# A change to a kernel

A Trainium2 kernel in raw Bass. Each change is traced through the code before it is run; then its result is given, and at the end why.

## The inputs

The reference program's inputs, by name, type and shape:

~~~text
x: float32 [32, 128, 128]
ctx_1024: float32 [32, 128, 128]
L0_attn_Wq: float32 [128, 1024]
L0_attn_Wk: float32 [128, 1024]
L0_attn_Wv: float32 [128, 1024]
L0_attn_Wo: float32 [1024, 128]
L0_attn_betas: float32 [1, 16, 1, 64]
L0_xattn_Wq: float32 [128, 128]
L0_xattn_Wk: float32 [128, 128]
L0_xattn_Wv: float32 [128, 128]
L0_ffn_Wg: float32 [128, 8]
L0_ffn_bg: float32 [8]
L0_ffn_W1: float32 [8, 128, 512]
L0_ffn_b1: float32 [8, 512]
L0_ffn_W2: float32 [8, 512, 128]
L0_ffn_b2: float32 [8, 128]
~~~

## The kernel

This version passes the check below. Parts that the changes do not touch are left out, as marked.

~~~python
from contextlib import ExitStack
import numpy as np
import concourse.bass as bass
from concourse import mybir
F32 = mybir.dt.float32
F32R = mybir.dt.float32r
U32 = mybir.dt.uint32
ALU = mybir.AluOpType
ACT = mybir.ActivationFunctionType
X = mybir.AxisListType.X
P = 128
B = 32
D = 128
H = 16
SEG = 2
L = 64
DK = 64
C = 16
J = L // H
HF = C * DK
BANK = 512
EPS = 1e-5
SM_SCALE = 1.0 / np.sqrt(DK)
E = 8
HID = 512
FT = HID // P
G = 4
# ... lines 28 to 33 stand in the diff
    head, seg = (tok % L) // J, tok // L
    z_sum = np.concatenate([(head[:, None] == np.arange(odd, L // J, 2)[None, :]) & (seg[:, None] <= 1 - n)
                            for odd in range(2) for n in range(2)], axis=1).astype(np.float32)
    half = D // 2
    scale_vec = (np.arange(0, D, 2, dtype=np.float32) + np.float32(0.4 * D)) / np.float32(1.4 * D)
    pos = np.arange(P, dtype=np.float32)
    scale = scale_vec[None, :] ** (pos / np.float32(512.0))[:, None]
    freqs = np.float32(1.0) / np.float32(10000.0) ** (np.arange(half, dtype=np.float32) / np.float32(half))
    ang = pos[:, None] * freqs[None, :]
    sin, cos = np.sin(ang), np.cos(ang)
    tabs = []
    for s in (scale, np.float32(1.0) / scale):
        for t in (cos, sin):
            tabs.append(np.repeat(t * s, 2, axis=-1).T)
    diff = pos[None, :] - pos[:, None]
    decay = np.where(diff >= 0, np.float32(0.96875) ** np.maximum(diff, 0), 0.0)
    def row(values):
        return np.tile(np.asarray(values, np.float32).reshape(1, -1), (P, 1))
    iota = row(np.arange(E))
    not_below = (tok[:, None] < tok[None, :]).astype(np.float32) - 1.0
    ones = np.ones((P, P), np.float32)
    tile_at = row(P * np.arange(NT))
    first = row(np.tile(np.arange(B) > 0, E))
# ... lines 57 to 70 stand in the diff
def run_steps(eng, step, n, peeled=1):
    for i in range(peeled):
        step(i, 0, True, i > 0)
        step(i, 1, True, True)
    with eng.Fori(peeled, n // 2) as i:
        step(i, 0, True, True)
        step(i, 1, True, True)
# ... lines 78 to 91 stand in the diff
    with eng.Fori(2, n // 2) as i:
        step(2 * i, 0)
        step(2 * i + 1, 1)
    for t in range(n, n + skew):
        step(t, t % 2)
def is_live(t, back, n):
    return not isinstance(t, int) or back <= t < n + back
def is_step(t, *values):
    return isinstance(t, int) and t in values
def norm_act(act, n, ready, sq_ready):
    act.wait_ge(ready, 3)
    act.activation(n["dev"][:, :], n["var"][:, :], ACT.Sqrt).then_inc(sq_ready, 1)
def norm_dve(dve, stats, n, ready, sq_ready):
    mean, var, rstd, tmp = (n[k][:, :] for k in ("mean", "var", "rstd", "tmp"))
    def col(c):
        return stats[:, :, c:c + 1].rearrange("p b o -> p (b o)")
    dve.tensor_tensor(mean, col(1), col(4), ALU.add)
    dve.tensor_tensor(tmp, col(1), col(4), ALU.subtract)
    dve.tensor_tensor(var, col(2), col(5), ALU.add).then_inc(ready, 1)
    dve.wait_ge(ready, 1)
    dve.tensor_scalar(mean, mean, 0.5, None, ALU.mult)
    dve.tensor_scalar(var, var, 1.0 / D, EPS, ALU.mult, ALU.add)
    dve.scalar_tensor_tensor(rstd, tmp, 0.25, tmp, ALU.mult, ALU.mult).then_inc(ready, 1)
    dve.wait_ge(ready, 2)
    dve.tensor_tensor(var, var, rstd, ALU.add).then_inc(ready, 1)
    dve.wait_ge(sq_ready, 1)
    dve.reciprocal(rstd, n["dev"][:, :]).then_inc(ready, 1)
    dve.wait_ge(ready, 4)
    dve.tensor_tensor(tmp, rstd, rstd, ALU.mult).then_inc(ready, 1)
    dve.wait_ge(ready, 5)
    dve.tensor_tensor(tmp, tmp, var, ALU.mult).then_inc(ready, 1)
    dve.wait_ge(ready, 6)
    dve.tensor_scalar(tmp, tmp, -0.5, 1.5, ALU.mult, ALU.add).then_inc(ready, 1)
    dve.wait_ge(ready, 7)
    dve.tensor_tensor(rstd, rstd, tmp, ALU.mult).then_inc(ready, 1)
    dve.wait_ge(ready, 8)
# ... lines 128 to 131 left out
def attention_phase(nc, consts, const, r_all, stats, x, Wq, Wk, Wv, Wo, betas, scratch_qv, scratch_z):
    with ExitStack() as ctx:
        def sb(name, shape):
            return ctx.enter_context(nc.sbuf_tensor(name, shape, F32))
        def sem(name):
            return ctx.enter_context(nc.semaphore(name))
        def cst(name):
            return const[:, CONST_AT[name][0]:CONST_AT[name][1]]
        w_k, w_q, w_v = (ctx.enter_context(nc.sbuf_tensor(n, [P, 2, HF], F32R)) for n in ("w_k", "w_q", "w_v"))
        w_o = sb("w_o", [P, C // 2, D])
        xT = ctx.enter_context(nc.sbuf_tensor("xT", [P, B + 1, 2, P], F32R))
# ... lines 143 to 166 left out
        banks = [ctx.enter_context(nc.psum_tensor(f"bank{i}", [P, BANK], F32)) for i in range(6)]
        proj_bank, turn_bank, score_bank = banks[0:2], banks[2:4], banks[4:6]
# ... lines 169 to 171 left out
        XL = 4
        x_loaded = [sem(f"x_loaded{i}") for i in range(XL)]
# ... lines 174 to 187 left out
        turned, qkT_evac, swap_loaded = sem("turned"), sem("qkT_evac"), sem("swap_loaded")
# ... lines 189 to 202 left out
        block = ctx.enter_context(nc.Block())
        @block.sync
        def _(sp):
            ident = slice(*CONST_AT["ident"])
# ... lines 207 to 244 left out
        def _(pool):
# ... lines 246 to 287 left out
            def step(t, p):
                if is_live(t, 2, B):
                    ungated_v(t - 2)
                    normal_q(t - 2)
                    normal_p(t - 2, 0)
                    normal_p(t - 2, 1)
                if is_live(t, 1, B):
                    sum_k(t - 1)
                if is_live(t, 0, B):
                    stage_x(t + 1, 1 - p)
            run_skewed(pool, step, B, 2)
        @block.tensor
        def _(pe):
# ... lines 301 to 660 left out
def retention_phase(nc, const, r_all, stats, ctx_in, Wq, Wk, Wv, preload):
    with ExitStack() as ctx:
        def sb(name, shape):
            return ctx.enter_context(nc.sbuf_tensor(name, shape, F32))
        def sem(name):
            return ctx.enter_context(nc.semaphore(name))
        def cst(name):
            return const[:, CONST_AT[name][0]:CONST_AT[name][1]]
# ... lines 669 to 672 left out
        norm = {n: sb("r_" + n, [P, B]) for n in ("mean", "var", "dev", "rstd", "tmp")}
# ... lines 674 to 685 left out
        dev_in, dev_out = sem("dev_in"), sem("dev_out")
# ... lines 687 to 690 left out
        projected, scaled, qh_ready, kh_ready = sem("projected"), sem("scaled"), sem("qh_ready"), sem("kh_ready")
        v_done, v_evac = sem("v_done"), sem("rv_evac")
        scored, decayed = sem("r_scored"), sem("decayed")
        out_done, r_ready, bn_done, stats_done = sem("out_done"), sem("r_ready"), sem("bn_done"), sem("stats_done")
        block = ctx.enter_context(nc.Block())
        @block.sync
        def _(sp):
            sp.dma_start(wq[:, :], Wq).then_inc(w_loaded, 16)
            sp.dma_start(wk[:, :], Wk).then_inc(w_loaded, 16)
            sp.dma_start(wv[:, :], Wv).then_inc(w_loaded, 16)
            def step(half, p, one, two):
                t = 2 * half + p
                if one:
                    if not is_step(t, 0, 1):
                        sp.wait_ge(cx_turned, t - 1)
                    sp.dma_start(cx[p][:, :, :], ctx_in[bass.ds(G * t, G)].rearrange("b p d -> p b d")).then_inc(cx_loaded[p], 16)
            run_steps(sp, step, NG)
            for target, source in preload:
                sp.dma_start(target, source).then_inc(preloaded, 16)
            sp.wait_ge(preloaded, 16 * len(preload))
        @block.gpsimd
        def _(pool):
            def step(half, p, one, two):
                t = 2 * half + p
                if one:
                    pool.wait_ge(x1_ready, t + 1)
                    pool.tensor_copy(r_all[:, bass.ds(G * t, G), :], x1[p][:, :, :]).then_inc(x1_kept, 1)
                    pool.wait_ge(scaled, 4 * t + 2)
                    if not is_step(t, 0, 1):
                        pool.wait_ge(scored, t - 1)
                    pool.tensor_tensor(qh[p][:, :, :], q_cos[:, :, :], q_sin[:, :, :], ALU.add).then_inc(qh_ready, 1)
                    pool.wait_ge(scaled, 4 * t + 4)
                    pool.tensor_tensor(kh[p][:, :, :], k_cos[:, :, :], k_sin[:, :, :], ALU.add).then_inc(kh_ready, 1)
            run_steps(pool, step, NG)
        @block.tensor
        def _(pe):
# ... lines 727 to 777 left out
        def _(act):
            norm_act(act, norm, dev_in, dev_out)
            def step(half, p, one, two):
                t = 2 * half + p
                if one:
                    act.wait_ge(cx_turned, t + 1)
                    if not is_step(t, 0):
                        act.wait_ge(v_done, t)
                    act.activation(cxT[:, :, :], bank["cxt"][:, :].rearrange("p (g t) -> p g t", g=G), ACT.Copy).then_inc(cxT_evac, 1)
                    act.wait_ge(x1_turned, t + 1)
                    act.activation(x1T[:, :, :], bank["x1t"][:, :].rearrange("p (g t) -> p g t", g=G), ACT.Copy).then_inc(x1T_evac, 1)
                    act.wait_ge(v_done, t + 1)
                    if not is_step(t, 0, 1):
                        act.wait_ge(out_done, t - 1)
                    act.activation(vh[p][:, :, :], bank["x1t"][:, :].rearrange("p (g t) -> p g t", g=G), ACT.Copy).then_inc(v_evac, 1)
            run_steps(act, step, NG)
        @block.vector
        def _(dve):
            norm_dve(dve, stats, norm, dev_in, dev_out)
            dve.wait_ge(w_loaded, 48)
            for w, rot in ((wq, wq_rot), (wk, wk_rot)):
                pairs = w[:, :].rearrange("p (i two) -> p i two", two=2)
                turned = rot[:, :].rearrange("p (i two) -> p i two", two=2)
                dve.tensor_scalar(turned[:, :, 0:1], pairs[:, :, 1:2], -1.0, None, ALU.mult).then_inc(rot_ready, 1)
                dve.tensor_copy(turned[:, :, 1:2], pairs[:, :, 0:1]).then_inc(rot_ready, 1)
            def residual(w):
# ... lines 804 to 806 left out
                dve.tensor_tensor(rb, bank["out"][:, :].rearrange("p (g t) -> p g t", g=G), rb, ALU.add).then_inc(r_ready, 1)
# ... lines 808 to 812 left out
            def step(half, p, one, two):
# ... lines 814 to 826 left out
                if two:
# ... lines 828 to 830 left out
                    dve.tensor_tensor(sc[:, :, :], bank["score"][:, :].rearrange("p (g t) -> p g t", g=G), four(cst("decay")),
                                      ALU.mult).then_inc(decayed, 1)
                if one:
                    for n, (name, table, dst) in enumerate((("q", "qcos", q_cos), ("qr", "qsin", q_sin),
# ... lines 835 to 838 left out
                        dve.tensor_tensor(dst[:, :, :], bank[name][:, :].rearrange("p (g t) -> p g t", g=G), four(cst(table)),
                                          ALU.mult).then_inc(scaled, 1)
            run_steps(dve, step, NG)
            residual(NG - 1)
def gate_phase(nc, const, r_all, x2_row, stats, top, tile_expert, token_of, row_to, biases, Wg, bg, b1, x2_rows):
    with ExitStack() as ctx:
        def sb(name, shape):
            return ctx.enter_context(nc.sbuf_tensor(name, shape, F32))
        def sem(name):
            return ctx.enter_context(nc.semaphore(name))
        def cst(name):
            return const[:, CONST_AT[name][0]:CONST_AT[name][1]]
        wg, bg_rep = sb("wg", [P, E]), sb("bg_rep", [P, E])
        norm = {n: sb("g_" + n, [P, B]) for n in ("mean", "var", "dev", "rstd", "tmp")}
        x2 = [sb(f"x2_{i}", [P, G, D]) for i in range(2)]
        x2T = [sb(f"x2T_{i}", [P, G, P]) for i in range(2)]
        logits, ex, hot = (sb(n, [P, B, E]) for n in ("logits", "ex", "hot"))
        total, index = (sb(n, [P, B]) for n in ("total", "index"))
# ... lines 857 to 860 left out
        after, expert_f = sb("after", [P, NT, E - 1]), sb("expert_f", [P, NT])
        row_of, place_f = sb("row_of", [P, E, B]), sb("place_f", [P, B])
        place, tile_u, row_u = (ctx.enter_context(nc.sbuf_tensor(n, [P, B], U32)) for n in ("place", "tile_u", "row_u"))
        in_row, in_tile = (ctx.enter_context(nc.sbuf_tensor(n, s, F32R)) for n, s in (("in_row", [P, B, P]), ("in_tile", [P, B, 2, NT])))
        at_tile = sb("at_tile", [P, B, NT])
        empty, token_at = sb("empty", [P, NT]), sb("token_at", [P, NT])
        list_bank = ctx.enter_context(nc.psum_tensor("list_bank", [P, BANK], F32))
        b1_bank = ctx.enter_context(nc.psum_tensor("b1_bank", [P, BANK], F32))
        rank_bank = ctx.enter_context(nc.psum_tensor("rank_bank", [P, 2, E, B], F32))
        turn = [ctx.enter_context(nc.psum_tensor(f"g_turn{i}", [P, BANK], F32)) for i in range(2)]
        logit_bank = [ctx.enter_context(nc.psum_tensor(f"g_logit{i}", [P, BANK], F32)) for i in range(2)]
        w_loaded, dev_in, dev_out = sem("g_w_loaded"), sem("g_dev_in"), sem("g_dev_out")
        x2_ready, x2_turned, x2T_evac, x2_kept = sem("x2_ready"), sem("x2_turned"), sem("x2T_evac"), sem("x2_kept")
        gated, logit_ready = sem("gated"), sem("logit_ready")
# ... lines 875 to 881 stand in the diff
        def by_expert(t):
            return t.rearrange("p b e -> p e b")
        @block.sync
        def _(sp):
# ... lines 886 to 896 stand in the diff
            pe.transpose(b1_bank[:, 0:E * FT], b1_rows[:, :], cst("ident")[0:E * FT, 0:E * FT]).then_inc(b1_turned, 1)
            def step(half, p, one, two):
                t = 2 * half + p
                u = t - 1
                q = 1 - p
                if one:
                    pe.wait_ge(x2_ready, t + 1)
                    if not is_step(t, 0, 1):
                        pe.wait_ge(x2T_evac, t - 1)
                    for i in range(G):
                        last = pe.transpose(turn[p][:, i * P:(i + 1) * P], x2[p][:, i, :], cst("ident"))
                    last.then_inc(x2_turned, 1)
                if two:
                    pe.wait_ge(x2T_evac, u + 1)
                    if not one:
                        pe.wait_ge(logit_ready, u - 1)
                    for i in range(G):
                        last = pe.matmul(logit_bank[q][:, i * E:(i + 1) * E], x2T[q][:, i, :], wg[:, :], start=True, stop=True)
                    last.then_inc(gated, 1)
# ... lines 916 to 918 left out
            pe.matmul(rank_bank[:, 0, :, :], cst("not_below"), by_expert(hot[:, :, :]), start=True, stop=True).then_inc(ranked, 1)
            for b in range(B):
# ... lines 921 to 925 left out
                last = pe.matmul(list_bank[:, 0:2 * NT], in_row[:, b, :], in_tile[:, b, :, :].rearrange("p o t -> p (o t)"), start=(b == 0), stop=(b == B - 1))
            last.then_inc(listed, 1)
        @block.scalar
        def _(act):
            norm_act(act, norm, dev_in, dev_out)
            def step(half, p, one, two):
                t = 2 * half + p
                if one:
                    act.wait_ge(x2_turned, t + 1)
                    if not is_step(t, 0, 1):
                        act.wait_ge(gated, t - 1)
                    act.activation(x2T[p][:, :, :], turn[p][:, :].rearrange("p (g t) -> p g t", g=G), ACT.Copy).then_inc(x2T_evac, 1)
# ... lines 938 to 943 stand in the diff
                act.activation(in_tile[:, half_b, 1, :], at_tile[:, half_b, :], ACT.Copy, scale=cst("token")).then_inc(token_ready, 1)
        @block.gpsimd
        def _(pool):
            def step(half, p, one, two):
# ... lines 948 to 954 stand in the diff
                dims = [P, B // 2, NT]
                pool.wait_ge(placed, i + 1)
                pool.tensor_tensor(in_tile[:, half_b, 0, :], at_tile[:, half_b, :],
                                   cst("batch")[:, half_b].unsqueeze(2).to_broadcast(dims), ALU.mult).then_inc(in_tile_ready, 1)
        @block.vector
        def _(dve):
            norm_dve(dve, stats, norm, dev_in, dev_out)
            dve.wait_ge(w_loaded, 48)
            dve.wait_ge(b1_turned, 1)
            dve.tensor_copy(biases[:, :, 0:FT], b1_bank[:, 0:E * FT].rearrange("p (e f) -> p e f", f=FT)).then_inc(b1_kept, 1)
            def add_bias(w, p):
                dve.wait_ge(gated, w + 1)
                dve.tensor_tensor(logits[:, bass.ds(G * w, G), :], logit_bank[p][:, 0:G * E].rearrange("p (g e) -> p g e", e=E),
                                  bg_rep[:, :].unsqueeze(1).to_broadcast([P, G, E]), ALU.add).then_inc(logit_ready, 1)
            def step(half, p, one, two):
                t = 2 * half + p
                if one:
                    if not is_step(t, 0, 1):
                        dve.wait_ge(x2_turned, t - 1)
                        dve.wait_ge(x2_kept, t - 1)
                    for i in range(G):
                        b = G * t + i
                        last = dve.tensor_scalar(x2[p][:, i, :], r_all[:, bass.ds(b, 1), :].rearrange("p o d -> p (o d)"),
                                                 norm["mean"][:, bass.ds(b, 1)], norm["rstd"][:, bass.ds(b, 1)], ALU.subtract, ALU.mult)
                    last.then_inc(x2_ready, 1)
                if not is_step(t, 0, 1):
                    add_bias(t - 2, p)
            run_steps(dve, step, NG)
            add_bias(NG - 1, (NG - 1) % 2)
            def bc(t):
                return t[:, :].unsqueeze(2).to_broadcast([P, B, E])
            iota = cst("iota").unsqueeze(1).to_broadcast([P, B, E])
            dve.wait_ge(logit_ready, NG)
            dve.tensor_reduce(top[:, :], logits[:, :, :], X, ALU.max).then_inc(done, 1)
            dve.wait_ge(done, 1)
            dve.tensor_tensor(hot[:, :, :], logits[:, :, :], bc(top), ALU.is_equal).then_inc(done, 1)
            dve.wait_ge(done, 2)
            dve.scalar_tensor_tensor(hot[:, :, :], hot[:, :, :], -float(E), iota, ALU.mult, ALU.add).then_inc(done, 1)
            dve.wait_ge(done, 3)
            dve.tensor_reduce(index[:, :], hot[:, :, :], X, ALU.min).then_inc(done, 1)
# ... lines 995 to 1026 stand in the diff
                    dims = [P, B // 2, NT]
                    dve.tensor_tensor(at_tile[:, s, :], cst("tile_at").unsqueeze(1).to_broadcast(dims),
                                      tile_u[:, s].unsqueeze(2).to_broadcast(dims), ALU.is_equal).then_inc(placed, 1)
# ... lines 1030 to 1055 stand in the diff
        def sem(name):
            return ctx.enter_context(nc.semaphore(name))
        def cst(name):
            return const[:, CONST_AT[name][0]:CONST_AT[name][1]]
        def two(name, shape):
            return [sb(f"{name}{i}", shape) for i in range(2)]
# ... lines 1062 to 1077 stand in the diff
        @block.sync
        def _(sp):
            def step(t, k, i):
                if not is_step(t, NT):
# ... lines 1082 to 1106 stand in the diff
            def turn(t, k, i):
# ... lines 1108 to 1114 stand in the diff
                one, two = not is_step(t, NT), not is_step(t, 0)
# ... lines 1116 to 1142 stand in the diff
                act.wait_ge(hid, 2 * t + part + 1)
                if part == 0 and not is_step(t, 0, 1):
                    act.wait_ge(y_done, t - 1)
# ... lines 1146 to 1157 stand in the diff
                dve.wait_ge(turned, t + 1)
# ... lines 1159 to 1247 stand in the diff
        r_all = ctx.enter_context(nc.sbuf_tensor("r_all", [P, B, D], F32))
# ... lines 1249 to 1256 stand in the diff
        top = ctx.enter_context(nc.sbuf_tensor("top", [P, B], F32))
        tile_expert, token_of, row_to = (ctx.enter_context(nc.sbuf_tensor(n, [P, NT], U32)) for n in ("tile_expert", "token_of", "row_to"))
# ... lines 1259 to 1268 stand in the diff
def kernel(**inputs):
    import numpy as _np
    import concourse.bacc as _bacc
    from concourse import mybir as _mybir
    from concourse.bass_utils import run_bass_kernel_spmd as _run
    nc = _bacc.Bacc("TRN2", target_bir_lowering=False, num_devices=1)
    arrays, args = {}, []
    for name in _NAMES:
        a = _np.ascontiguousarray(inputs[name])
        arrays[f"in_{name}_dram"] = a
        args.append(nc.dram_tensor(f"in_{name}_dram", a.shape, _mybir.dt.from_np(a.dtype), kind="ExternalInput").ap())
# ... lines 1280 to 1286 left out
~~~

## The check

Each version is built for the chip and then run in the instruction-level simulator with its race detector on. The run must end, and the outputs must be finite and agree with the reference within bounds. A version can fail by a data race, a semaphore race, a deadlock, NaN or inf, wrong values, a read of memory that it has not written, or a refusal by the build. The simulator fills memory that was never written with NaN and refuses most reads of bytes that still belong to an earlier tile.

## Change 1, to the kernel above

~~~diff
--- before.py
+++ after.py
@@ -28,6 +28,10 @@
 NG = B // G
 NT = B + E - 1
 WHOLE = 0xFFFFFF80
+EMPTY = 2.0 * P * B
+RING = 8
+LAG = 15
+ROOT = float(0x5F3759DF)
 def shape_constants():
     ident = np.eye(P, dtype=np.float32)
     tok = np.arange(P)
@@ -57,14 +61,13 @@
     batch = row(np.arange(B) + 1)
     token = tok[:, None].astype(np.float32)
     lane = row(np.arange(P))
-    spare_row = P * B + tok[:, None] + P * np.arange(NT)[None, :]
-    cols = [ident, z_sum] + tabs + [decay, iota, not_below, ones, tile_at, first, batch, token, spare_row, lane]
+    cols = [ident, z_sum] + tabs + [decay, iota, not_below, ones, tile_at, first, batch, token, lane]
     return np.ascontiguousarray(np.concatenate(cols, axis=1).astype(np.float32))
 CONST_AT = {}
 _at = 0
 for _n, _w in (("ident", P), ("z_sum", SEG * H), ("qcos", P), ("qsin", P), ("kcos", P), ("ksin", P),
                ("decay", P), ("iota", E), ("not_below", P), ("ones", P),
-               ("tile_at", NT), ("first", E * B), ("batch", B), ("token", 1), ("spare_row", NT), ("lane", P)):
+               ("tile_at", NT), ("first", E * B), ("batch", B), ("token", 1), ("lane", P)):
     CONST_AT[_n] = (_at, _at + _w)
     _at += _w
 NCONST = _at
@@ -78,14 +81,14 @@
     if n % 2:
         step(n // 2, 0, True, True)
     step(n // 2, n % 2, False, True)
-def run_fours(eng, step, n):
-    for t in range(4):
-        step(t, t, 0)
-    with eng.Fori(1, n // 4) as i:
-        for k in range(4):
-            step(4 * i + k, k, i)
-    for t in range(n - n % 4, n + 1):
-        step(t, t % 4, t // 4)
+def run_tiles(eng, step):
+    for t in range(2 * RING):
+        step(t, t % RING, t // RING)
+    with eng.Fori(2, NT // RING) as i:
+        for k in range(RING):
+            step(RING * i + k, k, i)
+    for t in range(NT - NT % RING, NT + 1):
+        step(t, t % RING, t // RING)
 def run_skewed(eng, step, n, skew):
     for t in range(4):
         step(t, t % 2)
@@ -875,7 +878,7 @@
         done, exp_done = sem("gate_done"), sem("gate_exp")
         b1_turned, b1_kept = sem("b1_turned"), sem("b1_kept")
         hot_ready, shifted, ranked, placed = sem("hot_ready"), sem("g_shifted"), sem("ranked"), sem("placed")
-        x2_stored = sem("x2_stored")
+        x2_stored, top_ready, top_kept = sem("x2_stored"), sem("top_ready"), sem("top_kept")
         in_row_ready, in_tile_ready, listed = sem("in_row_ready"), sem("in_tile_ready"), sem("listed")
         token_ready = sem("token_ready")
         block = ctx.enter_context(nc.Block())
@@ -886,11 +889,10 @@
             sp.dma_start(wg[:, :], Wg).then_inc(w_loaded, 16)
             sp.dma_start(bg_rep[:, :], bg.rearrange("(o e) -> o e", o=1).to_broadcast([P, E])).then_inc(w_loaded, 16)
             sp.dma_start(b1_rows[:, :], b1.rearrange("e (f p) -> (e f) p", p=P)).then_inc(w_loaded, 16)
-            for g in range(NG):
-                sp.wait_ge(x2_kept, g + 1)
-                sp.dma_start(x2_rows[G * g * P:(G * g + G) * P, :].rearrange("(b p) d -> p b d", p=P),
-                             x2_row[:, G * g:G * g + G, :]).then_inc(x2_stored, 16)
-            sp.wait_ge(x2_stored, 16 * NG)
+            sp.wait_ge(x2_kept, NG)
+            sp.wait_ge(top_kept, 1)
+            sp.dma_start(x2_rows.rearrange("(b p) d -> p b d", p=P), x2_row[:, :, :]).then_inc(x2_stored, 16)
+            sp.wait_ge(x2_stored, 16)
         @block.tensor
         def _(pe):
             pe.wait_ge(w_loaded, 48)
@@ -938,6 +940,8 @@
             run_steps(act, step, NG)
             act.wait_ge(shifted, 1)
             act.activation(ex[:, :, :], logits[:, :, :], ACT.Exp).then_inc(exp_done, 1)
+            act.wait_ge(top_ready, 1)
+            act.activation(x2_row[:, :, D:].rearrange("p b o -> p (b o)"), top[:, :], ACT.Copy).then_inc(top_kept, 1)
             for i in range(2):
                 half_b = slice(i * B // 2, (i + 1) * B // 2)
                 act.wait_ge(placed, i + 1)
@@ -948,7 +952,7 @@
                 t = 2 * half + p
                 if one:
                     pool.wait_ge(x2_ready, t + 1)
-                    pool.tensor_copy(x2_row[:, bass.ds(G * t, G), :], x2[p][:, :, :]).then_inc(x2_kept, 1)
+                    pool.tensor_copy(x2_row[:, bass.ds(G * t, G), 0:D], x2[p][:, :, :]).then_inc(x2_kept, 1)
             run_steps(pool, step, NG)
             for i in range(2):
                 half_b = slice(i * B // 2, (i + 1) * B // 2)
@@ -995,32 +999,36 @@
             dve.wait_ge(done, 4)
             dve.scalar_tensor_tensor(hot[:, :, :], iota, -float(E), bc(index), ALU.add, ALU.is_equal).then_inc(hot_ready, 1)
             dve.tensor_tensor(logits[:, :, :], logits[:, :, :], bc(top), ALU.subtract).then_inc(shifted, 1)
+            dve.wait_ge(exp_done, 1)
+            dve.tensor_reduce(total[:, :], ex[:, :, :], X, ALU.add).then_inc(done, 1)
+            dve.wait_ge(done, 5)
+            dve.reciprocal(top[:, :], total[:, :]).then_inc(top_ready, 1)
             dve.wait_ge(ranked, 1)
             dve.tensor_tensor_scan(upto_batch[:, :, :].rearrange("p e b -> p (e b)"), cst("first"),
                                    rank_bank[:, 1, :, :].rearrange("p e b -> p (e b)"), 0.0, ALU.mult, ALU.add).then_inc(done, 1)
-            dve.wait_ge(done, 5)
+            dve.wait_ge(done, 6)
             last_of = upto_batch[:, :, B - 1:].rearrange("p e o -> p (e o)")
             dve.tensor_scalar(padded[:, :], last_of, P - 1.0, None, ALU.add).then_inc(done, 1)
             dve.tensor_tensor(row_of[:, :, :], upto_batch[:, :, :], rank_bank[:, 0, :, :], ALU.add).then_inc(done, 1)
-            dve.wait_ge(done, 6)
+            dve.wait_ge(done, 7)
             dve.tensor_scalar(tiles[:, :], padded[:, :], WHOLE, None, ALU.bitwise_and).then_inc(done, 1)
-            dve.wait_ge(done, 8)
+            dve.wait_ge(done, 9)
             dve.tensor_tensor_scan(tile_end[:, :], cst("ones")[:, 0:E], tiles[:, :], 0.0, ALU.mult, ALU.add).then_inc(done, 1)
-            dve.wait_ge(done, 9)
+            dve.wait_ge(done, 10)
             dve.tensor_tensor(tile_start[:, :], tile_end[:, :], tiles[:, :], ALU.subtract).then_inc(done, 1)
-            dve.wait_ge(done, 10)
+            dve.wait_ge(done, 11)
             dve.tensor_tensor(row_of[:, :, :], row_of[:, :, :], tile_start[:, :].unsqueeze(2).to_broadcast([P, E, B]),
                               ALU.add).then_inc(done, 1)
-            dve.wait_ge(done, 11)
+            dve.wait_ge(done, 12)
             dve.tensor_tensor(row_of[:, :, :], row_of[:, :, :], by_expert(hot[:, :, :]), ALU.mult).then_inc(done, 1)
-            dve.wait_ge(done, 12)
+            dve.wait_ge(done, 13)
             dve.tensor_reduce(place_f[:, :], row_of[:, :, :].rearrange("p e b -> p b e"), X, ALU.add).then_inc(done, 1)
-            dve.wait_ge(done, 13)
+            dve.wait_ge(done, 14)
             dve.tensor_copy(place[:, :], place_f[:, :]).then_inc(done, 1)
-            dve.wait_ge(done, 14)
+            dve.wait_ge(done, 15)
             dve.tensor_scalar(tile_u[:, :], place[:, :], WHOLE, None, ALU.bitwise_and).then_inc(done, 1)
             dve.tensor_scalar(row_u[:, :], place[:, :], P - 1, None, ALU.bitwise_and).then_inc(done, 1)
-            dve.wait_ge(done, 16)
+            dve.wait_ge(done, 17)
             for g in range(NG):
                 if g % (NG // 2) == 0:
                     s = slice(G * g, G * g + B // 2)
@@ -1030,26 +1038,21 @@
                 s = slice(G * g, G * g + G)
                 dve.tensor_tensor(in_row[:, s, :], cst("lane").unsqueeze(1).to_broadcast([P, G, P]),
                                   row_u[:, s].unsqueeze(2).to_broadcast([P, G, P]), ALU.is_equal).then_inc(in_row_ready, 1)
-            dve.wait_ge(exp_done, 1)
-            dve.tensor_reduce(total[:, :], ex[:, :, :], X, ALU.add).then_inc(done, 1)
             dve.tensor_tensor(after[:, :, :], cst("tile_at").unsqueeze(2).to_broadcast([P, NT, E - 1]),
                               tile_end[:, 0:E - 1].unsqueeze(1).to_broadcast([P, NT, E - 1]), ALU.is_ge).then_inc(done, 1)
-            dve.wait_ge(done, 17)
-            dve.reciprocal(top[:, :], total[:, :])
             dve.wait_ge(done, 18)
             dve.tensor_reduce(expert_f[:, :], after[:, :, :], X, ALU.add).then_inc(done, 1)
             dve.wait_ge(done, 19)
             dve.tensor_copy(tile_expert[:, :], expert_f[:, :])
             dve.wait_ge(listed, 1)
             dve.tensor_copy(token_at[:, :], list_bank[:, NT:2 * NT])
-            dve.tensor_scalar(empty[:, :], list_bank[:, 0:NT], 0.0, None, ALU.is_equal).then_inc(done, 1)
+            dve.tensor_scalar(empty[:, :], list_bank[:, 0:NT], 0.0, EMPTY, ALU.is_equal, ALU.mult).then_inc(done, 1)
             dve.wait_ge(done, 20)
             dve.scalar_tensor_tensor(token_at[:, :], list_bank[:, 0:NT], float(P), token_at[:, :], ALU.mult, ALU.add).then_inc(done, 1)
-            dve.scalar_tensor_tensor(empty[:, :], cst("spare_row"), float(P), empty[:, :], ALU.add, ALU.mult).then_inc(done, 1)
-            dve.wait_ge(done, 22)
+            dve.wait_ge(done, 21)
             dve.tensor_scalar(token_of[:, :], token_at[:, :], -float(P), 0.0, ALU.add, ALU.max)
             dve.scalar_tensor_tensor(row_to[:, :], token_at[:, :], -float(P), empty[:, :], ALU.add, ALU.add)
-def expert_phase(nc, const, W1, w2, biases, tile_expert, token_of, row_to, x2_rows, y_rows):
+def expert_phase(nc, const, W1, w2, biases, tile_expert, token_of, row_to, x2_rows, out_rows):
     with ExitStack() as ctx:
         def sb(name, shape):
             return ctx.enter_context(nc.sbuf_tensor(name, shape, F32))
@@ -1062,16 +1065,21 @@
         def banks(name):
             return [ctx.enter_context(nc.psum_tensor(f"{name}{i}", [P, BANK], F32)) for i in range(2)]
         y = sb("y", [P, NT, D])
-        xs = [sb(f"xs{i}", [P, D]) for i in range(4)]
+        xs = [sb(f"xs{i}", [P, D + 1]) for i in range(RING)]
         w1_cur = [sb(f"w1_cur{i}", [P, HID]) for i in range(4)]
         xT, hT = two("e_xT", [P, P]), two("hT", [P, FT, P])
+        stats = sb("e_stats", [P, NT + 1, 6])
+        mean, var, tmp = (two("e_" + n, [P, G]) for n in ("mean", "var", "tmp"))
+        rstd, less = two("e_rstd", [P, G]), two("e_less", [P, G])
+        bits = [ctx.enter_context(nc.sbuf_tensor(f"e_bits{i}", [P, G], U32)) for i in range(2)]
         turn_bank, y_bank = banks("e_turn"), banks("y_bank")
         h_bank = [banks("h_bank_a"), banks("h_bank_b")]
-        x_loaded = [sem(f"xs_loaded{i}") for i in range(4)]
+        x_loaded = [sem(f"xs_loaded{i}") for i in range(RING)]
         w1_loaded = [sem(f"w1_loaded{i}") for i in range(4)]
         turned, xT_evac = sem("e_turned"), sem("e_xT_evac")
         hid, hid_done = sem("hid"), sem("hid_done")
-        y_done, y_kept, stored = sem("y_done"), sem("y_kept"), sem("y_stored")
+        y_done, y_added, y_summed, measured = sem("y_done"), sem("y_added"), sem("y_summed"), sem("e_measured")
+        chain, normed, scaled, stored = sem("e_chain"), sem("e_normed"), sem("e_scaled"), sem("y_stored")
         block = ctx.enter_context(nc.Block())
         def expert_of(eng, t):
             return eng.value_load(tile_expert[0:1, bass.ds(t, 1)], min_val=0, max_val=E - 1)
@@ -1082,25 +1090,25 @@
                     e = expert_of(sp, t)
                     if not is_step(t, 0, 1, 2, 3):
                         sp.wait_ge(hid, 2 * (t - 3))
-                    sp.dma_start(w1_cur[k][:, :], W1[bass.ds(e, 1)].rearrange("o d h -> d (o h)")).then_inc(w1_loaded[k], 16)
-            run_fours(sp, step, NT)
+                    sp.dma_start(w1_cur[k % 4][:, :], W1[bass.ds(e, 1)].rearrange("o d h -> d (o h)")).then_inc(w1_loaded[k % 4], 16)
+            run_tiles(sp, step)
         @block.gpsimd
         def _(pool):
             def gather(t):
+                if t >= RING:
+                    pool.wait_ge(y_summed, t - RING + 1)
+                    pool.wait_ge(turned, t - RING + 1)
+                pool.indirect_dma_start(xs[t % RING][:, :], None, x2_rows,
+                                        bass.IndirectOffsetOnAxis(ap=token_of[:, t:t + 1], axis=0)).then_inc(x_loaded[t % RING], 16)
+            def scatter(t):
+                pool.wait_ge(scaled, t + 1)
+                pool.indirect_dma_start(out_rows, bass.IndirectOffsetOnAxis(ap=row_to[:, t:t + 1], axis=0), y[:, t, :], None,
+                                        bounds_check=P * B - 1, oob_is_err=False).then_inc(stored, 16)
+            for t in range(NT + LAG):
                 if t < NT:
-                    if t > 3:
-                        pool.wait_ge(turned, t - 3)
-                    pool.indirect_dma_start(xs[t % 4][:, :], None, x2_rows,
-                                            bass.IndirectOffsetOnAxis(ap=token_of[:, t:t + 1], axis=0)).then_inc(x_loaded[t % 4], 16)
-            def scatter(t):
-                pool.wait_ge(y_kept, t + 1)
-                pool.indirect_dma_start(y_rows, bass.IndirectOffsetOnAxis(ap=row_to[:, t:t + 1], axis=0),
-                                        y[:, t, :], None).then_inc(stored, 16)
-            for t in range(6):
-                gather(t)
-            for t in range(NT):
-                gather(t + 6)
-                scatter(t)
+                    gather(t)
+                if t >= LAG:
+                    scatter(t - LAG)
             pool.wait_ge(stored, 16 * NT)
         @block.tensor
         def _(pe):
@@ -1108,7 +1116,7 @@
                 pe.wait_ge(x_loaded[k], 16 * (i + 1))
                 if not is_step(t, 0, 1):
                     pe.wait_ge(xT_evac, t - 1)
-                pe.transpose(turn_bank[k % 2][:, 0:P], xs[k][:, :], cst("ident")).then_inc(turned, 1)
+                pe.transpose(turn_bank[k % 2][:, 0:P], xs[k][:, 0:D], cst("ident")).then_inc(turned, 1)
             turn(0, 0, 0)
             def step(t, k, i):
                 p, u, q = k % 2, t - 1, 1 - k % 2
@@ -1116,27 +1124,27 @@
                 if two:
                     e = expert_of(pe, u)
                 if one:
-                    pe.wait_ge(w1_loaded[k], 16 * (i + 1))
+                    pe.wait_ge(w1_loaded[k % 4], 16 * (RING // 4 * i + k // 4 + 1))
                     pe.wait_ge(xT_evac, t + 1)
                     if not is_step(t, 0, 1):
                         pe.wait_ge(hid_done, FT * (t - 1))
                     for part in range(2):
                         for f in range(FT // 2 * part, FT // 2 * (part + 1)):
-                            last = pe.matmul(h_bank[p][part][:, f * P:(f + 1) * P], w1_cur[k][:, f * P:(f + 1) * P], xT[p][:, :],
+                            last = pe.matmul(h_bank[p][part][:, f * P:(f + 1) * P], w1_cur[k % 4][:, f * P:(f + 1) * P], xT[p][:, :],
                                              start=True, stop=True)
                         last.then_inc(hid, 1)
                         if part == 0 and not is_step(t, NT - 1):
-                            turn(t + 1, (k + 1) % 4, i + (k + 1) // 4)
+                            turn(t + 1, (k + 1) % RING, i + (k + 1) // RING)
                 if two:
                     if not is_step(t, 1, 2):
-                        pe.wait_ge(y_kept, u - 1)
+                        pe.wait_ge(y_added, u - 1)
                     pe.wait_ge(hid_done, FT * (u + 1))
                     for f in range(FT):
                         last = pe.matmul(y_bank[q][:, 0:D], hT[q][:, f, :],
                                          w2[:, bass.ds(e, 1), f, :].rearrange("p o d -> p (o d)"),
                                          start=(f == 0), stop=(f == FT - 1))
                     last.then_inc(y_done, 1)
-            run_fours(pe, step, NT)
+            run_tiles(pe, step)
         @block.scalar
         def _(act):
             def hidden(t, p, part, e):
@@ -1146,12 +1154,22 @@
                 for f in range(FT // 2 * part, FT // 2 * (part + 1)):
                     act.activation(hT[p][:, f, :], h_bank[p][part][:, f * P:(f + 1) * P], ACT.Silu,
                                    bias=biases[:, bass.ds(e, 1), f:f + 1].rearrange("p o d -> p (o d)")).then_inc(hid_done, 1)
+            def normalise(v, c, h, group):
+                if c == 0:
+                    act.wait_ge(normed, group + 1)
+                act.activation(y[:, bass.ds(v, 1), :].rearrange("p o d -> p (o d)"), y[:, bass.ds(v, 1), :].rearrange("p o d -> p (o d)"),
+                               ACT.Identity, scale=rstd[h][:, c:c + 1], bias=less[h][:, c:c + 1]).then_inc(scaled, 1)
             def step(t, k, i):
                 if not is_step(t, NT):
                     e = expert_of(act, t)
-                    for part in range(2):
-                        hidden(t, k % 2, part, e)
-            run_fours(act, step, NT)
+                    hidden(t, k % 2, 0, e)
+                    hidden(t, k % 2, 1, e)
+                if not is_step(t, *range(9)):
+                    j = k - 9 + 2 * RING
+                    normalise(t - 9, j % G, j // G % 2, 2 * i + j // G - 4)
+            run_tiles(act, step)
+            for v in range(NT - 8, NT):
+                normalise(v, v % G, v // G % 2, v // G)
         @block.vector
         def _(dve):
             def evac(t, p):
@@ -1159,89 +1177,77 @@
                 if not is_step(t, 0, 1):
                     dve.wait_ge(hid, 2 * (t - 1))
                 dve.tensor_copy(xT[p][:, :], turn_bank[p][:, 0:P]).then_inc(xT_evac, 1)
-            def keep(u, q):
+            def add(u, q):
                 e = expert_of(dve, u)
                 dve.wait_ge(y_done, u + 1)
                 dve.tensor_tensor(y[:, bass.ds(u, 1), :].rearrange("p o d -> p (o d)"), y_bank[q][:, 0:D],
-                                  biases[:, bass.ds(e, 1), FT:].rearrange("p o d -> p (o d)"), ALU.add).then_inc(y_kept, 1)
+                                  biases[:, bass.ds(e, 1), FT:].rearrange("p o d -> p (o d)"), ALU.add).then_inc(y_added, 1)
+            def keep(u, k):
+                yu = y[:, bass.ds(u, 1), :].rearrange("p o d -> p (o d)")
+                dve.wait_ge(y_added, u + 1)
+                dve.scalar_tensor_tensor(yu, yu, xs[k][:, D:], xs[k][:, 0:D], ALU.mult, ALU.add).then_inc(y_summed, 1)
+                dve.wait_ge(y_summed, u + 1)
+                dve.bn_stats(stats[:, bass.ds(u, 1), :].rearrange("p o d -> p (o d)"),
+                             y[:, bass.ds(u, 1), :].rearrange("p o d -> p (o d)")).then_inc(measured, 1)
+            def spread(u, h, at):
+                def col(c):
+                    return stats[:, bass.ds(u - G + 1, G), c:c + 1].rearrange("p b o -> p (b o)")
+                dve.wait_ge(measured, u + 1)
+                dve.tensor_tensor(mean[h][:, :], col(1), col(4), ALU.add)
+                dve.tensor_tensor(tmp[h][:, :], col(1), col(4), ALU.subtract)
+                dve.tensor_tensor(var[h][:, :], col(2), col(5), ALU.add).then_inc(chain, 1)
+                dve.wait_ge(chain, at + 1)
+                dve.tensor_scalar(mean[h][:, :], mean[h][:, :], 0.5, None, ALU.mult)
+                dve.tensor_scalar(var[h][:, :], var[h][:, :], 1.0 / D, EPS, ALU.mult, ALU.add)
+                dve.scalar_tensor_tensor(tmp[h][:, :], tmp[h][:, :], 0.25, tmp[h][:, :], ALU.mult, ALU.mult).then_inc(chain, 1)
+                dve.wait_ge(chain, at + 2)
+                dve.tensor_tensor(var[h][:, :], var[h][:, :], tmp[h][:, :], ALU.add).then_inc(chain, 1)
+            def guess(h, at):
+                dve.wait_ge(chain, at + 3)
+                dve.tensor_scalar(bits[h][:, :], var[h][:, :].bitcast(U32), 1, None, ALU.logical_shift_right).then_inc(chain, 1)
+                dve.wait_ge(chain, at + 4)
+                dve.tensor_scalar(rstd[h][:, :].bitcast(U32), bits[h][:, :], -1.0, ROOT, ALU.mult, ALU.add).then_inc(chain, 1)
+            def polish(h, at):
+                dve.wait_ge(chain, at)
+                dve.tensor_tensor(tmp[h][:, :], rstd[h][:, :], rstd[h][:, :], ALU.mult).then_inc(chain, 1)
+                dve.wait_ge(chain, at + 1)
+                dve.tensor_tensor(tmp[h][:, :], tmp[h][:, :], var[h][:, :], ALU.mult).then_inc(chain, 1)
+                dve.wait_ge(chain, at + 2)
+                dve.tensor_scalar(tmp[h][:, :], tmp[h][:, :], -0.5, 1.5, ALU.mult, ALU.add).then_inc(chain, 1)
+                dve.wait_ge(chain, at + 3)
+                dve.tensor_tensor(rstd[h][:, :], rstd[h][:, :], tmp[h][:, :], ALU.mult).then_inc(chain, 1)
+            def finish(h, at):
+                dve.wait_ge(chain, at)
+                dve.scalar_tensor_tensor(less[h][:, :], mean[h][:, :], -1.0, rstd[h][:, :], ALU.mult, ALU.mult).then_inc(normed, 1)
+            def norm(part, u, h, at):
+                if part == 0:
+                    spread(u, h, at)
+                elif part == 1:
+                    guess(h, at)
+                    polish(h, at + 5)
+                elif part == 2:
+                    polish(h, at + 9)
+                else:
+                    polish(h, at + 13)
+                    finish(h, at + 17)
+            CHAIN = 17
             evac(0, 0)
             def step(t, k, i):
-                q = 1 - k % 2
                 if not is_step(t, NT - 1, NT):
-                    evac(t + 1, q)
+                    evac(t + 1, 1 - k % 2)
                 if not is_step(t, 0):
-                    keep(t - 1, q)
-            run_fours(dve, step, NT)
-def finish_phase(nc, r_all, x2_row, stats, top, y_rows, out):
-    with ExitStack() as ctx:
-        def sb(name, shape):
-            return ctx.enter_context(nc.sbuf_tensor(name, shape, F32))
-        def sem(name):
-            return ctx.enter_context(nc.semaphore(name))
-        y_tok = sb("y_tok", [P, B, D])
-        norm = {n: sb("o_" + n, [P, B]) for n in ("mean", "var", "dev", "rstd", "tmp")}
-        o = sb("o", [P, B, D])
-        y_loaded = [sem(f"y_loaded{g}") for g in range(NG)]
-        added, added_pool, stats_done, scaled = sem("f_added"), sem("f_added_pool"), sem("f_stats"), sem("f_scaled")
-        dev_in, dev_out, stored = sem("f_dev_in"), sem("f_dev_out"), sem("o_stored")
-        o_ready, o_ready_pool = sem("o_ready"), sem("o_ready_pool")
-        pool_adds = tuple(range(2, NG, 3))
-        pool_norms = (NG // 2,)
-        block = ctx.enter_context(nc.Block())
-        def normalise(eng, g, done):
-            for b in range(G * g, G * g + G):
-                last = eng.tensor_scalar(o[:, b, :], r_all[:, b, :], norm["mean"][:, b:b + 1], norm["rstd"][:, b:b + 1],
-                                         ALU.subtract, ALU.mult)
-            last.then_inc(done, 1)
-        @block.sync
-        def _(sp):
-            for g in range(NG):
-                b = G * g
-                sp.dma_start(y_tok[:, b:b + G, :], y_rows[b * P:(b + G) * P, :].rearrange("(b p) d -> p b d", p=P)).then_inc(y_loaded[g], 16)
-            ready = {o_ready: 0, o_ready_pool: 0}
-            for g in range(NG):
-                by = o_ready_pool if g in pool_norms else o_ready
-                ready[by] += 1
-                sp.wait_ge(by, ready[by])
-                sp.dma_start(out[G * g:G * g + G].rearrange("b p d -> p b d"), o[:, G * g:G * g + G, :]).then_inc(stored, 16)
-            sp.wait_ge(stored, 16 * NG)
-        @block.scalar
-        def _(act):
-            norm_act(act, norm, dev_in, dev_out)
-        @block.gpsimd
-        def _(pool):
-            for n, g in enumerate(pool_adds):
-                s = slice(G * g, G * g + G)
-                pool.wait_ge(y_loaded[g], 16)
-                pool.tensor_tensor(y_tok[:, s, :], y_tok[:, s, :], top[:, s].unsqueeze(2).to_broadcast([P, G, D]), ALU.mult).then_inc(scaled, 1)
-                pool.wait_ge(scaled, n + 1)
-                pool.tensor_tensor(r_all[:, s, :], y_tok[:, s, :], x2_row[:, s, :], ALU.add).then_inc(added_pool, 1)
-            pool.wait_ge(dev_in, 8)
-            for g in pool_norms:
-                normalise(pool, g, o_ready_pool)
-        @block.vector
-        def _(dve):
-            own = others = 0
-            for g in range(NG):
-                if g in pool_adds:
-                    others += 1
-                    dve.wait_ge(added_pool, others)
-                else:
-                    dve.wait_ge(y_loaded[g], 16)
-                    for b in range(G * g, G * g + G):
-                        last = dve.scalar_tensor_tensor(r_all[:, b, :], y_tok[:, b, :], top[:, b:b + 1], x2_row[:, b, :],
-                                                        ALU.mult, ALU.add)
-                    last.then_inc(added, 1)
-                    own += 1
-                    dve.wait_ge(added, own)
-                for b in range(G * g, G * g + G):
-                    last = dve.bn_stats(stats[:, b, :], r_all[:, b, :])
-                last.then_inc(stats_done, 1)
-            dve.wait_ge(stats_done, NG)
-            norm_dve(dve, stats, norm, dev_in, dev_out)
-            for g in range(NG):
-                if g not in pool_norms:
-                    normalise(dve, g, o_ready)
+                    j = k - 1 + RING
+                    add(t - 1, 1 - k % 2)
+                    keep(t - 1, j % RING)
+                    if not is_step(t, 1, 2, 3):
+                        j = k - 4 + RING
+                        norm(j % G, t - 1, j // G % 2, CHAIN * (2 * i + j // G - 2))
+            run_tiles(dve, step)
+            last = NT // G
+            for part in range(1 + (NT - 4) % G, G):
+                norm(part, NT - 1, (last - 1) % 2, CHAIN * (last - 1))
+            for part in range(G):
+                norm(part, NT - 1, last % 2, CHAIN * last)
 def build(nc, x, context, Wq, Wk, Wv, Wo, betas, xWq, xWk, xWv, Wg, bg, W1, b1, W2, b2, consts, out):
     with ExitStack() as ctx:
         const = ctx.enter_context(nc.sbuf_tensor("const", [P, NCONST], F32))
@@ -1249,8 +1255,7 @@
         stats = ctx.enter_context(nc.sbuf_tensor("stats", [P, B, 6], F32))
         scratch_qv = nc.dram_tensor("scratch_qv", (B + 1, P, C, 2 * DK), F32, kind="Internal").ap()
         scratch_z = nc.dram_tensor("scratch_z", (B + 1, 2, SEG, H // 2, DK), F32, kind="Internal").ap()
-        x2_rows = nc.dram_tensor("x2_rows", (B * P, D), F32, kind="Internal").ap()
-        y_rows = nc.dram_tensor("y_rows", ((B + NT) * P, D), F32, kind="Internal").ap()
+        x2_rows = nc.dram_tensor("x2_rows", (B * P, D + 1), F32, kind="Internal").ap()
         attention_phase(nc, consts, const, r_all, stats, x, Wq, Wk, Wv, Wo, betas, scratch_qv, scratch_z)
         w2 = ctx.enter_context(nc.sbuf_tensor("w2", [P, E, FT, D], F32))
         biases = ctx.enter_context(nc.sbuf_tensor("biases", [P, E, FT + D], F32))
@@ -1259,10 +1264,9 @@
         preload = ((w2[:, :, :, :], W2.rearrange("e (f p) d -> p e f d", p=P)),
                    (biases[:, :, FT:], b2.rearrange("(o e) d -> o e d", o=1).to_broadcast([P, E, D])))
         retention_phase(nc, const, r_all, stats, context, xWq, xWk, xWv, preload)
-        x2_row = ctx.enter_context(nc.sbuf_tensor("x2_row", [P, B, D], F32))
+        x2_row = ctx.enter_context(nc.sbuf_tensor("x2_row", [P, B, D + 1], F32))
         gate_phase(nc, const, r_all, x2_row, stats, top, tile_expert, token_of, row_to, biases, Wg, bg, b1, x2_rows)
-        expert_phase(nc, const, W1, w2, biases, tile_expert, token_of, row_to, x2_rows, y_rows)
-        finish_phase(nc, r_all, x2_row, stats, top, y_rows, out)
+        expert_phase(nc, const, W1, w2, biases, tile_expert, token_of, row_to, x2_rows, out.rearrange("b p d -> (b p) d"))
 _NAMES = ["x", "ctx_1024", "L0_attn_Wq", "L0_attn_Wk", "L0_attn_Wv", "L0_attn_Wo", "L0_attn_betas",
           "L0_xattn_Wq", "L0_xattn_Wk", "L0_xattn_Wv", "L0_ffn_Wg", "L0_ffn_bg", "L0_ffn_W1", "L0_ffn_b1",
           "L0_ffn_W2", "L0_ffn_b2"]
~~~

### Trace

1. Hunks in diff order.
- Constants EMPTY = 8192, RING = 8, LAG = 15, ROOT; `spare_row` leaves the constant table.
- `run_fours` becomes `run_tiles`.
- Gate: semaphores `top_ready` and `top_kept`; one x2 store; `top` copied into column D of `x2_row`; the softmax total moved earlier; `done` renumbered; `empty` scaled by EMPTY.
- Expert: `xs` has 8 slots of D+1; new `stats`, `mean`, `var`, `tmp`, `rstd`, `less`, `bits`; semaphores `y_added`, `y_summed`, `measured`, `chain`, `normed`, `scaled`; a scatter with a bounds check straight to `out`.
- ACT gains `normalise`; DVE gains `keep` and `norm`.
- `finish_phase` and `y_rows` go; `x2_rows` and `x2_row` get D+1 columns.

2. `run_tiles`: NT = 32 + 8 - 1 = 39. Static t = 0..15, then `Fori(2, 4)` gives t = 16..31, then t = 32..39 with i = 4. Each t from 0 to 39 runs once. Closed.

3. Gate counts. `total` makes `done` 5 and the scan 6. `padded` and `row_of` make 7 and 8, `tiles` 9, `tile_end` 10, `tile_start` 11, the two `row_of` updates 12 and 13, `place_f` 14, `place` 15, the pair of masks 17. `after` makes 18, `expert_f` 19, `empty` 20, `token_at` 21. The waits 5, 6, 7, 9 through 15, 17, 18, 19, 20, 21 match.

4. Does `dve.reciprocal(top[:, :], total[:, :])` overwrite `top` while the subtraction still reads it? The subtraction increments `shifted`, ACT waits for it before Exp, and DVE waits `exp_done` 1 before the reduction. Closed. ACT waits `top_ready` only after Exp has been issued, so there is no cycle.

5. Store. SP waits `x2_kept` NG and `top_kept` 1, so columns 0:D and column D are written before the DMA; `sp.wait_ge(x2_stored, 16)` closes the phase. `finish_phase` took its waits with it, and Pool's `stored` wait of 16 * NT stays.

6. Row indices. A real row gives (b+1)*128 + tok - 128, at most 4095. An empty one gives 0 - 128 + 8192 = 8064, above the bound 4095 with `oob_is_err=False`. `token_of` is clamped to 0, so empty lanes gather a valid row. Whether a skipped row still lets the DMA post its full increment is not something the Trainium skill says; it is left out of the verdict.

7. Ring of `xs`. gather(8) waits `y_summed` 1 and `turned` 1, hence tile 0's last DVE read and its transpose. `keep` has no wait on `x_loaded`, but `y_done` follows the transpose, which waited on it. For w1 at t = 21 (i = 2, k = 5): 16 * (4 + 1 + 1) = 96, the sixth load of slot 1. Both close.

8. Pool deadlock? scatter(0) comes after gather(15) and needs `scaled` 1, from ACT step 9, which needs `normed` 1 from DVE step 7. That step needs tiles up to 8. All are gathered, so no cycle.

9. `chain`: spread 3, guess 2, three polishes of 4, total 17. Waits at+3, at+4, then at+5, at+9, at+13 and finish at at+17 agree. DVE t = 4 gives part 0, u = 3, h = 0, at = 2 + 2 - 2 = 0. t = 13 (k = 5, i = 1) gives j = 9, part 1, h = 0, at = 34: group 2. ACT t = 9 gives v = 0, c = 0, h = 0, group 0; t = 39 gives v = 30, c = 2, h = 1, group 7. The mapping holds inside the loop.

10. Reuse of `rstd`. There are two copies, so group 2 rewrites what group 0 used. Writer: `guess` at DVE step 13, `rstd[h][:, :].bitcast(U32)`, h = 0. Last reader of group 0: `scale=rstd[h][:, c:c + 1]` for v = 3, at ACT step 12. Is that read ordered before the write?
- ACT step 12 issues `hidden(t, k % 2, 0, e)`, `hidden(t, k % 2, 1, e)`, then `normalise(3, ...)`.
- Before `guess`, DVE step 13 runs `add(12)`, which waits `y_done` 13. PE made that after `hid_done` 4 * 13 = 52, the last increment of hidden(12).
- That increment precedes normalise(3) in ACT's stream, so it says nothing about normalise(3) having read.
- `evac(14)` needs `turned` 15, from PE step 13, whose `hid_done` wait is 48: no later than hidden(11).
- normalise(3) increments `scaled`. Only Pool waits on that: `pool.wait_ge(scaled, t + 1)`, in scatters issued after gather(15). Tile 14 is gathered before any of them.
Nothing orders the two accesses. The write usually comes later in time, since PE and DVE work intervenes, but by no wait. The same one-step gap repeats for every reuse in the loop.

11. `less` in the loop: group 2's `finish` is at DVE step 15, after hidden(14), which ACT issued after normalise(3). The Trainium skill gives ScalarE a strict FIFO queue, and hidden(14) sits two normalises later. This one is accepted.

12. Tail. After the loop DVE runs group 9 with h = 9 % 2 = 1. The last wait tied to ACT is `y_done` 39, so hidden(38). After hidden(38) ACT still issues v = 29, v = 30 at step 39, and v = 31 after the loop, all reading `rstd[1]` and `less[1]` of group 7. DVE's `guess`, `polish` and `finish` for group 9 write both with no wait on `scaled`. Here `less` is unprotected as well, confirming the gap in step 10.

13. Statistics of the last group. `norm(part, NT - 1, last % 2, ...)` calls spread(38), which reads `bass.ds(u - G + 1, G)`: tiles 35..38 in columns 0..3. ACT takes v = 36 with `v % G` = 0, which is tile 35's column; 37 and 38 are shifted likewise. A wrong mean and rstd follow, but they reach `out` only if the tokens fill more than 36 tiles, which depends on the routing. Row 39 of `stats` is never read.

14. Operands: Identity with scale and bias as [P, 1] SBUF columns, fp32, is a form the Trainium skill's ScalarE page gives. `scalar_tensor_tensor` on `yu` in place has aligned elements, and all its inputs start at partition 0. The shift goes into a U32 tile, and the ROOT subtraction is fp32, a rough seed that three Newton steps repair. No refusal shows.

15. Weighing: the counts, ring and gate order close. The leading fault is the reuse of `rstd`, and in the tail also `less`, with no wait by DVE on ACT's `scaled`; the missing order is there on every schedule, and first arises at tile 12. The column shift of tiles 36 to 38 comes later and depends on the data. The forecast is a data race between DVE's write of `rstd` and ACT's `normalise`.

Verdict before the run: it fails with a data race (chance of passing: 8 in 100).

### Result

The version failed with a data race.

~~~text
RaceCondition: Single-core race (core 0)
WRITE(e_rstd0) without proper synchronization with prior op READ(e_rstd0) which is Activation instruction #936, but this WRITE is only synchronized with Activation instructions through #935.
Prior Instruction I-6820 : ACT Activation out=[dt.float32@y_set+384:[[4992, 128], [1, 128]]] in=[dt.float32@y_set+384:[[4992, 128], [1, 128]], dt.float32@e_less0_set+3:[[4, 128], [1, 1]], dt.float32@e_rstd0_set+3:[[4, 128], [1, 1]], 0] func=ActivationFunctionType.Identity  update:S[e_scaled]++1
Current Instruction I-8185 : DVE TensorScalarPtr wait:S[e_chain]>=38 out=[dt.uint32@e_rstd0_set:[[4, 128], [1, 4]]] in=[dt.uint32@e_bits0_set:[[4, 128], [1, 4]], -1, 1597463007] op0=AluOpType.mult reverse0=False op1=AluOpType.add reverse1=False apply_transpose=False is_tensor_scalar_addr=False is_scalar_tensor_tensor=False is_tensor_tensor_scan=False negate_second_output=False  update:S[e_chain]++1
~~~

## Trying a fix

Steps 10 and 12 found it: `guess` for group 2 writes `e_rstd0` at chain 38 (34 + 4), while ACT #936 reads column 3 for v = 3 (y offset 384); DVE is ordered only through #935. `less` shares the tail gap. Step 13's shifted columns are mended too.

~~~diff
--- before.py
+++ after.py
@@ -1220,8 +1220,11 @@
                 dve.wait_ge(chain, at)
                 dve.scalar_tensor_tensor(less[h][:, :], mean[h][:, :], -1.0, rstd[h][:, :], ALU.mult, ALU.mult).then_inc(normed, 1)
-            def norm(part, u, h, at):
+            def norm(part, u, h, group):
+                at = CHAIN * group
                 if part == 0:
                     spread(u, h, at)
                 elif part == 1:
+                    if not is_step(group, 0, 1):
+                        dve.wait_ge(scaled, G * (group - 1))
                     guess(h, at)
                     polish(h, at + 5)
@@ -1242,11 +1245,12 @@
                     if not is_step(t, 1, 2, 3):
                         j = k - 4 + RING
-                        norm(j % G, t - 1, j // G % 2, CHAIN * (2 * i + j // G - 2))
+                        norm(j % G, t - 1, j // G % 2, 2 * i + j // G - 2)
             run_tiles(dve, step)
             last = NT // G
             for part in range(1 + (NT - 4) % G, G):
-                norm(part, NT - 1, (last - 1) % 2, CHAIN * (last - 1))
+                norm(part, NT - 1, (last - 1) % 2, last - 1)
+            dve.bn_stats(stats[:, NT, :], y[:, NT - 1, :]).then_inc(measured, 1)
             for part in range(G):
-                norm(part, NT - 1, last % 2, CHAIN * last)
+                norm(part, NT, last % 2, last)
 def build(nc, x, context, Wq, Wk, Wv, Wo, betas, xWq, xWk, xWv, Wg, bg, W1, b1, W2, b2, consts, out):
     with ExitStack() as ctx:
~~~

Group g now waits for `scaled` 4(g - 1), so all four reads of group g - 2 precede both overwrites. The last read is at ACT step 4g + 4, the wait at DVE step 4g + 5, hence no cycle; group 9 needs 32, given by v = 31. A filler row 39 brings `measured` to 40 and aligns tiles 36 to 38. The skipped scatters' increments and the seed arithmetic stay as risks. Chance of passing: 85 in 100.

The patched version passed the check.

The pass confirms the wait on `scaled`: it cures the `rstd` race in the loop and the `rstd` and `less` gap in the tail (not run on a chip). DVE now holds `guess` for ACT's fourth normalise of group g - 2. The message names only the race in the loop; that the tail had the same gap rests on the printed code. The filler row for tiles 36 to 38 answers a fault that the code shows, but no run tested that hunk alone, so it is not proven.

## Why change 1 failed

The deciding rule, from the message: a write needs a wait that covers the other engine's earlier read. The Trainium skill's architecture page calls unsynchronised access by independent engines a real hazard. Before the change `finish_phase` wrote its [P, B] `rstd` for all tiles at once and reused no copy between groups. PE and DVE work may delay this write, so whether a chip would corrupt data is unclear (not run).

The trace in hindsight. The forecast before the run was right. Step 10 decided it, naming the exact pair and the one-instruction gap.

False in step 9: "at = 2 + 2 - 2 = 0". At t = 4, i is 0, so the bracket is 0 + 2 - 2; the value 0 stands.

False in step 11: hidden(14) "sits two normalises later". After normalise(3) only normalise(4) precedes it; the order claimed still holds.

Step 12's tail recounts correctly; the message does not show it. Step 13's second fault, tiles 35 to 38 used for group 9, is real in the code. The patched version lacks it, as `spread` gets u = NT there and reads rows 36 to 39, but no run showed the wrong values.

Step 6's doubt about skipped rows closes for the simulator only, as the patched version leaves the scatter and Pool's `stored` wait unchanged. Step 10's "usually comes later" is a guess about timing.

To carry over. When a change double-buffers small per-group values between two engines, find the wait by which the writer learns of the last read. A wait on work issued just before that read leaves it uncovered, and the drain after the loop needs its own check.
